# A change to a kernel

A Trainium2 kernel in raw Bass. Each change is traced through the code before it is run; then its result is given, and at the end why.

## The inputs

From the reference program:

~~~python
kernel_name = 'mk_decoder_preln_d1_seqx_r2_c53a22'
~~~

The reference program's inputs, by name, type and shape:

~~~text
x: float32 [8, 224, 512]
ctx_1024: float32 [8, 750, 512]
mask_BxS2_bk0: bool [8, 750]
L0_attn_qkv_w: float32 [768, 512]
L0_attn_qkv_alpha: float32 [768, 1]
L0_attn_bias_q: float32 [1, 16, 1, 1]
L0_attn_bias_k: float32 [1, 16, 1, 1]
L0_attn_q_alpha: float32 [1, 16, 1, 1]
L0_attn_q_zp: float32 [1, 16, 1, 1]
L0_attn_k_alpha: float32 [1, 16, 1, 1]
L0_attn_k_zp: float32 [1, 16, 1, 1]
L0_attn_v_alpha: float32 [1, 16, 1, 1]
L0_attn_v_zp: float32 [1, 16, 1, 1]
L0_attn_attn_alpha: float32 [1, 16, 1, 1]
L0_attn_attn_zp: float32 [1, 16, 1, 1]
L0_attn_proj_w: float32 [512, 256]
L0_attn_proj_b: float32 [512]
L0_attn_proj_alpha: float32 [512, 1]
L0_xattn_Wq: float32 [512, 32]
L0_xattn_bq: float32 [32]
L0_xattn_Wk: float32 [512, 32]
L0_xattn_bk: float32 [32]
L0_xattn_Wv: float32 [512, 32]
L0_xattn_bv: float32 [32]
L0_xattn_Wout: float32 [512, 512]
L0_xattn_bout: float32 [512]
L0_ffn_gamma: float32 [512]
L0_ffn_beta: float32 [512]
L0_ffn_Wr: float32 [512, 8]
L0_ffn_br: float32 [8]
L0_ffn_W1: float32 [8, 512, 2048]
L0_ffn_b1: float32 [8, 2048]
L0_ffn_W2: float32 [8, 2048, 512]
L0_ffn_b2: float32 [8, 512]
~~~

## The kernel

This version passes the check below. Parts that the changes do not touch are left out, as marked.

~~~python
from contextlib import ExitStack
import concourse.bass as bass
from concourse import mybir
F32 = mybir.dt.float32
F16 = mybir.dt.float16
BF16 = mybir.dt.bfloat16
I32 = mybir.dt.int32
U32 = mybir.dt.uint32
U8 = mybir.dt.uint8
ALU = mybir.AluOpType
ACT = mybir.ActivationFunctionType
AX = mybir.AxisListType
EPS_LN = 1e-5
EPS_SIGMA = 1e-8
MAGIC = 12582912.0
Q4 = (-8.0, 7.0)
Q8 = (-128.0, 127.0)
MASKED = -1e-32
class Uses:
    def __init__(self, order):
        self.bank, self.nth, self.per_batch = {}, {}, {}
        for name, bank in order:
            self.bank[name] = bank
            self.nth[name] = self.per_batch.get(bank, 0)
            self.per_batch[bank] = self.nth[name] + 1
    def before(self, name, n):
        return n * self.per_batch[self.bank[name]] + self.nth[name]
    def upto(self, name, n):
        return n * self.per_batch[self.bank[name]] + self.nth[name] + 1
def decoder_layer(nc, A, out, scr):
    BATCH, SEQ, DIM = A["x"].shape
    CTX = A["ctx"].shape[1]
    O3 = A["qkv_w"].shape[0]
    CH = O3 // 3
    HEADS = A["q_alpha"].shape[1]
    HD = CH // HEADS
    PT = SEQ // 2
    TILES = BATCH * 2
    C4 = DIM // 128
    OC = O3 // 128
    XD = A["Wq"].shape[1]
    XREP = DIM // XD
    KC = 6
    KT = CTX // KC
    EXPERTS, _, FF = A["W1"].shape
    SCALE = float(HD) ** -0.5
    INV_SQRT_DIM = float(DIM) ** -0.5
    assert PT == 112 and KT == 125 and DIM == 512 and HD == 16 and XD == 32 and EXPERTS == 8
    SLOT = 128
    PICKS = 2 * BATCH * SEQ
    FFN_TILES = PICKS // SLOT + EXPERTS
    FC = FF // 128
    PIECE = C4 * 128 + DIM
    NSTAGE = 2
    EACH = 2
    ATT = 16
    STEPS = ATT + 8
    SRING, PRING = 2, 3
    CTXT_AT = {0: 0, 1: 1, 4: 2, 8: 3, 10: 4, 11: 5}
    KV_AT = {12: 0, 14: 1}
    KVN_AT, COV_AT = 16, 18
    XT_AT = {2: 0, 3: 1}
    QKV_AT = {5: 0, 6: 1, 7: 2}
    CLIP_AT, VN_AT = 8, 9
    SPLIT_AT = {9: 0, 20: 1}
    EARLY = EACH * (BATCH - 2)
    order = []
    for q in range(STEPS):
        if q < ATT:
            order.append((("s", q), q % SRING))
        if 3 <= q < ATT + 3:
            order.append((("pt", q - 3), 2 + (q - 3) % 2))
        if q in (4, 12):
            order.append((("o", q // 8), 4))
        if q in (13, 21):
            order.append((("oT", q // 8 - 1), 3))
        if q in (14, 22):
            order.append((("pj", q // 8 - 1), 2))
    order += [(u, 5) for u in (("x2T", 0), ("x2T", 1), "q2", "y", "var", "qn", ("st", 0), ("st", 1), ("st", 2), "av",
                               "hT", ("wo", 0), ("wo", 1), ("x4T", 0), ("x4T", 1), "lg")]
    order += [(("ctxT", k), 6) for k in range(KC)] + [(u, 6) for u in (("kv", 0), ("kv", 1), "kvN", "C")]
    order += [(u, 7) for u in (("xT", 0), ("xT", 1), ("qkv", 0), ("qkv", 1), ("qkv", 2), "vN")]
    U = Uses(order)
    with ExitStack() as ctx:
        def sb(name, shape, dt):
            return ctx.enter_context(nc.sbuf_tensor(name, shape, dt))
        def sem(name):
            return ctx.enter_context(nc.semaphore(name))
        B = [ctx.enter_context(nc.psum_tensor(f"bank{i}", [128, 512], F32)) for i in range(8)]
        filled = [sem(f"filled{i}") for i in range(8)]
        drained = [sem(f"drained{i}") for i in range(8)]
        ident = sb("ident", [128, 128], F32)
        ident16 = sb("ident16", [128, 128], F16)
        ones16 = sb("ones16", [128, 128], F16)
        onesf = sb("onesf", [128, 128], F32)
        tri16 = sb("tri16", [128, 128], F16)
        powm = sb("powm", [128, 2], F32)
        nmagic = sb("nmagic", [128, 1], F32)
        powh = sb("powh", [128, 2], F32)
        heads_of = sb("heads_of", [HEADS, 2, 128], F32)
        parity_i = sb("parity_i", [128, 1], I32)
        parity = sb("parity", [128, 2], F32)
        sel32 = sb("sel32", [128, XD], F32)
        headp = sb("headp", [HEADS, 8], F32)
        rchan = sb("rchan", [128, 2, 3], F32)
        chan = sb("chan", [128, 2, 8], F32)
        alpha_o = sb("alpha_o", [128, OC], F32)
        ralpha_o = sb("ralpha_o", [128, OC], F32)
        palc = sb("palc", [128, DIM // 128], F32)
        rpalc = sb("rpalc", [128, DIM // 128], F32)
        scaleA = sb("scaleA", [128, OC], F32)
        biasB = sb("biasB", [128, OC], F32)
        zpc = sb("zpc", [128, OC], F32)
        rowp = sb("rowp", [PT, 5, HEADS], F32)
        cH = sb("cH", [PT, HEADS], F32)
        ncH = sb("ncH", [PT, HEADS], F32)
        zH = sb("zH", [PT, HEADS], F32)
        nzH = sb("nzH", [PT, HEADS], F32)
        oscale = sb("oscale", [PT, HEADS], F32)
        palpha = sb("palpha", [PT, DIM], F32)
        projb = sb("projb", [PT, DIM], F32)
        boutb = sb("boutb", [PT, DIM], F32)
# ... lines 123 to 143 left out
        WORK_WORDS = 9220
        class Region:
            def __init__(self, whole):
                self.whole, self.at = whole, 0
            def take(self, parts, n, dt=F32):
                words = n if dt in (F32, I32, U32) else (n + 1) // 2
                t = self.whole[0:parts, self.at:self.at + words]
                self.at += words
                assert self.at <= self.whole.shape[1], self.at
                return t if dt == F32 else t.bitcast(dt)
        lent = Region(w_exp[:, 1].rearrange("p a f n -> p (a f n)").bitcast(F32))
        ctx_in = lent.take(KT, KC * DIM).rearrange("p (k c) -> p k c", k=KC)
        ctxT = lent.take(128, C4 * CTX).rearrange("p (c k) -> p c k", c=C4)
        x_in = lent.take(PT, 2 * DIM).rearrange("p (j c) -> p j c", j=2)
        xn = lent.take(PT, 2 * DIM).rearrange("p (j c) -> p j c", j=2)
        xh = lent.take(128, C4 * SEQ, F16).rearrange("p (c t) -> p c t", c=C4)
        xl = lent.take(128, C4 * SEQ, F16).rearrange("p (c t) -> p c t", c=C4)
        kvT = lent.take(2 * XD, CTX)
        raw_at, q_at = lent.at, KC * DIM
        uq = lent.take(128, OC * SEQ).rearrange("p (o t) -> p o t", o=OC)
        Pb = lent.take(128, PRING * 2 * SEQ).rearrange("p (r h t) -> p r h t", r=PRING, h=2)
        Eb = lent.take(128, PRING * 2 * SEQ).rearrange("p (r h t) -> p r h t", r=PRING, h=2)
        x2n = lent.take(PT, 2 * DIM).rearrange("p (j c) -> p j c", j=2)
        x2T = lent.take(128, C4 * SEQ).rearrange("p (c t) -> p c t", c=C4)
        o32 = lent.take(PT, CH)
        oT = lent.take(128, CH // 128 * PT).rearrange("p (c t) -> p c t", c=CH // 128)
        work = sb("work", [128, WORK_WORDS], F32)
        own = Region(work[:, :])
# ... lines 172 to 180 left out
        def tokens_last(region):
            return region.take(128, 2 * SEQ, F16).rearrange("p (o t) -> p o t", o=2)
        def tokens_first(region):
            return region.take(PT, 2 * CH, F16).rearrange("p (j c) -> p j c", j=2)
# ... lines 185 to 207 left out
        ssa = own.take(PT, ATT * 2).rearrange("p (q h) -> p q h", h=2)
        ra = own.take(PT, ATT * 2).rearrange("p (q h) -> p q h", h=2)
        lg = own.take(PT, 2 * EXPERTS).rearrange("p (j e) -> p j e", j=2)
        mlg = own.take(PT, 2)
        pe8 = own.take(PT, 2 * EXPERTS).rearrange("p (j e) -> p j e", j=2)
        psum8 = own.take(PT, 2)
        pr8 = own.take(PT, 2)
        prob = own.take(PT, 2 * EXPERTS).rearrange("p (j e) -> p j e", j=2)
        top8 = own.take(PT, 16).rearrange("p (j e) -> p j e", j=2)
        idx8 = own.take(PT, 16, U32).rearrange("p (j e) -> p j e", j=2)
        idxf = own.take(PT, 4).rearrange("p (j e) -> p j e", j=2)
        prep = Region(lent.whole[:, raw_at:])
        qkv_raw = prep.take(128, OC * DIM).rearrange("p (t c) -> p t c", t=OC)
        wout_raw = prep.take(128, XREP * XD // 128 * DIM).rearrange("p (t c) -> p t c", t=DIM // 128)
        proj_raw = prep.take(128, DIM // 128 * CH).rearrange("p (t c) -> p t c", t=DIM // 128)
        prep2 = Region(lent.whole[:, q_at:q_at + C4 * CTX])
        qkv_int = prep2.take(128, OC * DIM, F16).rearrange("p (t c) -> p t c", t=OC)
        proj_int = prep2.take(128, DIM // 128 * CH).rearrange("p (t c) -> p t c", t=DIM // 128)
        ffn = Region(work[:, :])
        xg = ffn.take(128, 2 * DIM, F16)
        xgT = ffn.take(128, 8 * 128, F16).rearrange("p (c t) -> p c t", c=8)
        h32 = ffn.take(128, 2 * 512).rearrange("p (r n) -> p r n", r=2)
        hTh = ffn.take(128, FC * 128, F16).rearrange("p (f t) -> p f t", f=FC)
        hTl = ffn.take(128, FC * 128, F16).rearrange("p (f t) -> p f t", f=FC)
        ysb = ffn.take(128, DIM)
        marks = ffn.take(PT, TILES * EXPERTS, F16)
        cum = [ffn.take(PT, TILES * EXPERTS).rearrange("p (t e) -> p t e", t=TILES) for _ in range(2)]
        cnt = ffn.take(PT, TILES * EXPERTS).rearrange("p (t e) -> p t e", t=TILES)
        slot_of = ffn.take(PT, TILES * EXPERTS).rearrange("p (t e) -> p t e", t=TILES)
        prod = ffn.take(PT, TILES * 2 * EXPERTS).rearrange("p (t k e) -> p t k e", t=TILES, k=2)
        posf = ffn.take(PT, TILES * 2).rearrange("p (t k) -> p t k", t=TILES)
        tot_i = ffn.take(PT, EXPERTS, I32)
        tl = ffn.take(PT, EXPERTS)
        ends = [ffn.take(PT, EXPERTS) for _ in range(2)]
        base = ffn.take(PT, EXPERTS)
        base_row = ffn.take(PT, EXPERTS)
        zsel = ffn.take(EXPERTS, EXPERTS)
        zsum = ffn.take(EXPERTS, 1)
        tile_no = ffn.take(1, FFN_TILES * (EXPERTS - 1)).rearrange("p (t e) -> p t e", e=EXPERTS - 1)
        past = ffn.take(1, FFN_TILES * (EXPERTS - 1)).rearrange("p (t e) -> p t e", e=EXPERTS - 1)
        expert_f = ffn.take(1, FFN_TILES)
        b1raw = ffn.take(128, 128)
        NOUT = 2
        fin = Region(work[:, :])
        y0 = fin.take(PT, NOUT * DIM).rearrange("p (r c) -> p r c", r=NOUT)
        y1 = fin.take(PT, NOUT * DIM).rearrange("p (r c) -> p r c", r=NOUT)
        rs = fin.take(PT, NOUT * DIM).rearrange("p (r c) -> p r c", r=NOUT)
        oo = fin.take(PT, NOUT * DIM).rearrange("p (r c) -> p r c", r=NOUT)
        crow = fin.take(2 * EXPERTS, DIM)
        coefT = stage[0:2 * EXPERTS].rearrange("p s n -> p (s n)")[:, 0:TILES * PT].rearrange("p (t n) -> p t n", t=TILES)
        coef = sb("coef", [PT, TILES, 2 * EXPERTS], F32)
        ssum = sb("ssum", [PT, TILES], F32)
        pos = sb("pos", [PT, TILES, 2], U32)
        zero_at = sb("zero_at", [EXPERTS, 1], U32)
        tile_tab = sb("tile_tab", [1, EXPERTS + 1], I32)
        expert_of = sb("expert_of", [1, FFN_TILES], I32)
        b1T = sb("b1T", [128, EXPERTS * FC], F32)
        xs_back = lent.whole[0:PT, 0:TILES * DIM].bitcast(F16).rearrange("p (t c) -> p t c", t=TILES)
        loaded = sem("loaded")
        consts = sem("consts")
        prep_v = sem("prep_v")
        prep_p = sem("prep_p")
        ctx_loaded = sem("ctx_loaded")
        x_loaded = sem("x_loaded")
        stats = [sem(f"stats{k}") for k in range(4)]
        eps_added = [sem(f"eps_added{k}") for k in range(4)]
        rstd_ready = [sem(f"rstd_ready{k}") for k in range(4)]
        normed = [sem(f"normed{k}") for k in range(4)]
        xpb_ready = sem("xpb_ready")
        xh_ready = sem("xh_ready")
        kvc_ready = sem("kvc_ready")
        qkv_ready = sem("qkv_ready")
        vz_ready = sem("vz_ready")
        nb_ready = sem("nb_ready")
        exp_done = sem("exp_done")
        ra_ready = sem("ra_ready")
        affine_done = sem("affine_done")
        p_ready = sem("p_ready")
        av_done = sem("av_done")
        x1_ready = sem("x1_ready")
        x1b_ready = sem("x1b_ready")
        sg_ready = sem("sg_ready")
        diag_ready = sem("diag_ready")
        res_ready = sem("res_ready")
        xn4_ready = sem("xn4_ready")
        xsh_ready = sem("xsh_ready")
        xs_ready = sem("xs_ready")
        res_stored = sem("res_stored")
        xs_stored = sem("xs_stored")
        mlg_ready = sem("mlg_ready")
        pe_ready = sem("pe_ready")
        picked = sem("picked")
        va = sem("va")
        vb = sem("vb")
        xr_loaded = sem("xr_loaded")
        zero_filled = sem("zero_filled")
        piece_loaded = [sem(f"piece_loaded{k}") for k in range(NSTAGE)]
        high_done = sem("high_done")
        split_done = sem("split_done")
        b1_loaded = sem("b1_loaded")
        marked = sem("marked")
        routed = sem("routed")
        back_loaded = sem("back_loaded")
        scattered = sem("scattered")
        xg_loaded = sem("xg_loaded")
        xT_filled = sem("xT_filled")
        xT_ready = sem("xT_ready")
        h_filled = sem("h_filled")
        relu_done = sem("relu_done")
        hh_ready = sem("hh_ready")
        hs_ready = sem("hs_ready")
        y_filled = sem("y_filled")
        y_drained = sem("y_drained")
        y_stored = sem("y_stored")
        crow_loaded = sem("crow_loaded")
        b2_loaded = sem("b2_loaded")
        coef_filled = sem("coef_filled")
# ... lines 325 to 335 left out
        VA_STEPS, VB_STEPS, VC_STEPS, VX_STEPS = 3, 2 * ATT, 12, 1
        PREP_V = 5
        CONSTS = 24
# ... lines 339 to 350 left out
        def load_piece(sp, e, f, k):
            sp.dma_start(stage[:, k, 0:C4 * 128].rearrange("p (e f c m) -> p e f c m", e=1, f=1, c=C4),
                         w1_all[:, bass.ds(e, 1), bass.ds(f, 1)]).then_inc(piece_loaded[k], 16)
            sp.dma_start(stage[:, k, C4 * 128:PIECE].unsqueeze(1).unsqueeze(1),
                         w2_all[:, bass.ds(e, 1), bass.ds(f, 1)]).then_inc(piece_loaded[k], 16)
        def row(name):
            v = A[name]
            return v.rearrange("c u -> u c") if len(v.shape) == 2 else v.rearrange("(u c) -> u c", u=1)
        def col(name):
            return A[name].rearrange("(c u) -> c u", u=1)
        def over(v, parts):
            return v.to_broadcast([parts, v.shape[1]])
        def wait_apart(eng, *waits):
            waits = [(s, eng.to_reg(value)) for s, value in waits]
            eng.wait_ge(loaded, LOADED)
            for s, value in waits:
                eng.wait_ge(s, value)
# ... lines 368 to 381 left out
            (wkv[:, :, 0:XD], A["Wk"].rearrange("(c p) d -> p c d", p=128)),
            (wkv[:, :, XD:2 * XD], A["Wv"].rearrange("(c p) d -> p c d", p=128)),
            (bkv[0:XD, :], col("bk")),
            (bkv[XD:2 * XD, :], col("bv")),
            (wq2[:, :, :], A["Wq"].rearrange("(c p) d -> p c d", p=128)),
            (bq2[:, :], col("bq")),
            (wr[:, :, :], A["Wr"].rearrange("(c p) e -> p c e", p=128)),
        ]
        for i, name in enumerate(("q_alpha", "q_zp", "k_alpha", "k_zp", "v_alpha", "v_zp", "bias_q", "bias_k")):
            loads.append((headp[:, i:i + 1], A[name].rearrange("a h b c -> h (a b c)")))
        for i, name in enumerate(("attn_alpha", "attn_zp", "v_alpha", "q_alpha", "k_alpha")):
            loads.append((rowp[:, i, :], over(A[name].rearrange(by_head), PT)))
        LOADED = 16 * len(loads)
        def splits(n):
            return not isinstance(n, int) or n < BATCH - 2
        def pipeline(eng, early, late, context, cross, project):
            def batch(n, b, first=False, last=False):
                for q in range(STEPS + 1):
                    if q < STEPS:
                        early(q, n, b)
                    if q > 0:
                        context(q - 1, n, b)
                        if not first:
                            cross(q - 1, n - 1, 1 - b)
                        if not last:
                            project(q - 1, n + 1, 1 - b)
                    if q < STEPS:
                        late(q, n, b)
            for q in range(STEPS):
                project(q, 0, 0)
            batch(0, 0, first=True)
            with eng.Fori(0, (BATCH - 2) // 2) as m:
                batch(2 * m + 1, 1)
                batch(2 * m + 2, 0)
            batch(BATCH - 1, 1, last=True)
            for q in range(STEPS):
                cross(q, BATCH - 1, 1)
        @block.sync
        def _(sp):
            for k, (dst, src) in enumerate(loads):
                with nc.allow_non_contiguous_dma(reason="small parameter vectors"):
                    sp.dma_start(dst, src).then_inc(loaded, 16)
            def load_x(n):
                sp.dma_start(x_in.unsqueeze(1), x_rows[:, bass.ds(n, 1)]).then_inc(x_loaded, 16)
            def load_ctx(n):
                sp.dma_start(ctx_in.unsqueeze(1), ctx_rows[:, bass.ds(n, 1)]).then_inc(ctx_loaded, 16)
            def load_residual(n):
                sp.dma_start(xpb.unsqueeze(1), x_rows[:, bass.ds(n, 1)]).then_inc(xr_loaded, 16)
            def store_batch(n, b):
                sp.wait_ge(res_ready, n + 1)
                sp.dma_start(res_rows[:, bass.ds(n, 1)], x1s[b].unsqueeze(1)).then_inc(res_stored, 16)
                sp.wait_ge(xs_ready, n + 1)
                sp.dma_start(xs_rows[:, bass.ds(n, 1)], xs.unsqueeze(1)).then_inc(xs_stored, 16)
            def load_early(i):
                for k in range(EACH):
                    sp.wait_ge(split_done, i)
                    load_piece(sp, 0, i + k, k)
            def batch(n, b, more_x=True, more=True, before=True):
                if more_x:
                    sp.wait_ge(normed[0], n + 2)
                    load_x(n + 2)
                if before and more:
                    load_early(EACH * (n - 1))
                if more:
                    last = ("ctxT", KC - 1)
                    sp.wait_ge(filled[U.bank[last]], U.upto(last, n))
                    load_ctx(n + 1)
                if before:
                    store_batch(n - 1, 1 - b)
                if more:
                    sp.wait_ge(x1_ready, 2 * (n + 1))
                    load_residual(n + 1)
            load_x(0)
            load_ctx(0)
            load_residual(0)
            sp.wait_ge(consts, CONSTS)
            sp.dma_start(xg_all, zeros16.unsqueeze(1).to_broadcast([SLOT, FFN_TILES + 2, 2 * DIM])).then_inc(zero_filled, 16)
            sp.wait_ge(normed[0], 1)
            load_x(1)
            batch(0, 0, before=False)
            with sp.Fori(0, (BATCH - 4) // 2) as m:
                batch(2 * m + 1, 1)
                batch(2 * m + 2, 0)
            batch(BATCH - 3, 1)
            batch(BATCH - 2, 0, more_x=False)
            batch(BATCH - 1, 1, more_x=False, more=False)
            store_batch(BATCH - 1, 1)
            for i in range(EARLY, FC, EACH):
                load_early(i)
            sp.wait_ge(res_stored, 16 * BATCH)
            sp.wait_ge(xs_stored, 16 * BATCH)
            sp.wait_ge(picked, BATCH)
            sp.dma_start(xs_back, xs_all).then_inc(back_loaded, 16)
            sp.dma_start(b1raw, A["b1"].rearrange("e (f p) -> (e f) p", p=128)).then_inc(b1_loaded, 16)
            with sp.Fori(1, EXPERTS) as e:
                with sp.Fori(0, FC // NSTAGE) as i:
                    for k in range(NSTAGE):
                        sp.wait_ge(split_done, e * FC + i * NSTAGE + k - (NSTAGE - 1))
                        load_piece(sp, e, i * NSTAGE + k, k)
            sp.wait_ge(y_stored, 16 * FFN_TILES)
            sp.dma_start(crow[EXPERTS:2 * EXPERTS, :], A["b2"]).then_inc(b2_loaded, 16)
            with sp.Fori(0, TILES // NOUT) as i:
                for r in range(NOUT):
                    sp.wait_ge(c_drained, NOUT * i)
                    sp.dma_start(rs[:, r:r + 1], res_all[:, bass.ds(NOUT * i + r, 1)]).then_inc(res_loaded[r], 16)
                for r in range(NOUT):
                    sp.wait_ge(c_drained, NOUT * i + r + 1)
                    sp.dma_start(out_all[:, bass.ds(NOUT * i + r, 1)], oo[:, r:r + 1]).then_inc(out_stored[r], 16)
            for r in range(NOUT):
                sp.wait_ge(out_stored[r], 16 * TILES // NOUT)
        @block.gpsimd
        def _(pool):
            g = nc.gpsimd
            g.memset(ident[:, :], 0.0).then_inc(consts, 1)
            g.memset(sel32[:, :], 0.0).then_inc(consts, 1)
            g.memset(ones16[:, :], 1.0).then_inc(consts, 1)
            g.memset(onesf[:, :], 1.0).then_inc(consts, 1)
            g.memset(tri16[:, :], 1.0).then_inc(consts, 1)
            g.memset(heads_of[:, :, :], 1.0).then_inc(consts, 1)
            g.memset(powm[:, :], -0.5).then_inc(consts, 1)
            g.memset(nmagic[:, :], -MAGIC).then_inc(consts, 1)
            g.memset(powh[:, :], 0.5).then_inc(consts, 1)
            g.memset(kneg[:, :], 0.0).then_inc(consts, 1)
            g.memset(kvN[:, :, 2 * XD:2 * XD + 1], 1.0).then_inc(consts, 1)
            g.iota(iota8[:, :], pattern=[[1, EXPERTS]], base=0, channel_multiplier=0,
                   allow_small_or_imprecise_dtypes=True).then_inc(consts, 1)
            g.iota(parity_i[:, :], pattern=[[1, 1]], base=0, channel_multiplier=1).then_inc(consts, 1)
            pool.wait_ge(consts, 13)
            g.memset(kneg[0:XD, :], -1.0 / CTX).then_inc(consts, 1)
            g.affine_select(out=ident[:, :], in_=ident[:, :], compare_op=ALU.not_equal, fill=1.0, base=0,
                            pattern=[[-1, 128]], channel_multiplier=1).then_inc(consts, 1)
            g.affine_select(out=tri16[:, :], in_=tri16[:, :], compare_op=ALU.is_ge, fill=0.0, base=-1,
                            pattern=[[1, 128]], channel_multiplier=-1).then_inc(consts, 1)
            g.affine_select(out=heads_of[:, :, :], in_=heads_of[:, :, :], compare_op=ALU.is_ge, fill=0.0,
                            base=0, pattern=[[128, 2], [1, 128]], channel_multiplier=-HD).then_inc(consts, 1)
            pool.wait_ge(consts, 17)
            g.affine_select(out=heads_of[:, :, :], in_=heads_of[:, :, :], compare_op=ALU.is_ge, fill=0.0,
                            base=HD - 1, pattern=[[-128, 2], [-1, 128]], channel_multiplier=HD).then_inc(consts, 1)
            for a in range(128 // XD):
                g.affine_select(out=sel32[:, :], in_=sel32[:, :], compare_op=ALU.not_equal, fill=1.0,
                                base=-XD * a, pattern=[[-1, XD]], channel_multiplier=1).then_inc(consts, 1)
                pool.wait_ge(consts, 19 + a)
            g.tensor_copy(ident16[:, :], ident[:, :]).then_inc(consts, 1)
            g.memset(zeros16, 0.0).then_inc(consts, 1)
            pool.wait_ge(loaded, LOADED)
            def rstd_of(k, n):
                wait_apart(pool, (stats[k], n + 1))
                g.tensor_scalar(ve[:, k], mv[:, k, :, 1], EPS_LN, None, ALU.add).then_inc(eps_added[k], 1)
                pool.wait_ge(eps_added[k], n + 1)
                g.tensor_tensor(rstd[:, k], ve[:, k], powm[0:PT, :], ALU.pow).then_inc(rstd_ready[k], 1)
            def split_piece(w, f, i):
                k = f % NSTAGE
                wait_apart(pool, (piece_loaded[k], 32 * i + 32))
                g.tensor_scalar(w[:, 0, f, :], stage[:, k, :], 1.0, 0.0, ALU.mult, ALU.add).then_inc(high_done, 1)
                pool.wait_ge(high_done, NSTAGE * i + k + 1)
                g.tensor_tensor(w[:, 1, f, :], stage[:, k, :], w[:, 0, f, :], ALU.subtract).then_inc(split_done, 1)
            def project(q, n, b):
                if q == 0:
                    rstd_of(0, n)
            def context(q, n, b):
                pass
            def early(q, n, b):
                if q == 1:
                    pool.wait_ge(xr_loaded, 16 * (n + 1))
                    for j in range(2):
                        last = g.tensor_tensor(xpb[:, j], xpb[:, j], projb[:, :], ALU.add)
                    last.then_inc(xpb_ready, 1)
                if q in (15, 23):
                    if q == 15:
                        pool.wait_ge(xpb_ready, n + 1)
                    u = ("pj", q // 8 - 1)
                    pool.wait_ge(drained[U.bank[u]], U.upto(u, n))
                    j = q // 8 - 1
                    g.tensor_tensor(x1s[b][:, j], x1s[b][:, j], xpb[:, j], ALU.add).then_inc(x1_ready, 1)
            def late(q, n, b):
                q -= 1
                if 0 <= q < ATT:
                    if q >= PRING:
                        u = ("pt", q - PRING)
                        pool.wait_ge(filled[U.bank[u]], U.upto(u, n))
                    wait_apart(pool, (ra_ready, n * ATT + q + 1))
                    for h in range(2):
                        H = 2 * (q % 8) + h
                        last = g.tensor_scalar(Pb[0:PT, q % PRING, h], Eb[0:PT, q % PRING, h],
                                               ra[:, q, h:h + 1], zH[:, H:H + 1], ALU.mult, ALU.add)
                    last.then_inc(affine_done, 1)
            def cross(q, n, b):
                if q == 0:
                    rstd_of(1, n)
                if q == 1:
                    pool.wait_ge(x1_ready, 2 * (n + 1))
                    for j in range(2):
                        last = g.tensor_tensor(x2[:, j], x1s[b][:, j], boutb[:, :], ALU.add)
                    last.then_inc(x1b_ready, 1)
                if q == 6:
                    pool.wait_ge(drained[U.bank["var"]], U.upto("var", n))
                    g.tensor_tensor(sg, vr, powh[0:PT, :], ALU.pow).then_inc(sg_ready, 1)
                if q == 16:
                    rstd_of(2, n)
                if q == 17:
                    rstd_of(3, n)
                if q in SPLIT_AT and splits(n):
                    k = SPLIT_AT[q]
                    f = bass.ds(EACH * n + k, 1)
                    wait_apart(pool, (high_done, EACH * n + k + 1))
                    g.tensor_tensor(w_exp[:, 0, 1, f, :], stage[:, k:k + 1, :], w_exp[:, 0, 0, f, :],
                                    ALU.subtract).then_inc(split_done, 1)
            pipeline(pool, early, late, context, cross, project)
            for i in range(EARLY, FC):
                split_piece(w_exp[:, 0], i, i // NSTAGE)
            pool.wait_ge(picked, BATCH)
            g.iota(tile_no, pattern=[[1, FFN_TILES], [0, EXPERTS - 1]], base=0, channel_multiplier=0,
                   allow_small_or_imprecise_dtypes=True).then_inc(numbered, 1)
            pool.wait_ge(zero_filled, 16)
            pool.wait_ge(back_loaded, 16)
            pool.wait_ge(routed, 1)
# ... lines 598 to 602 left out
            def split_expert(e, place, first):
                if not first:
                    done = pool.value_load(tile_tab[0:1, bass.ds(e - 1, 1)], min_val=0, max_val=FFN_TILES)
                    wait_apart(pool, (y_filled, done))
                for f in range(FC):
                    split_piece(w_exp[:, place], f, e * (FC // NSTAGE) + f // NSTAGE)
# ... lines 609 to 623 left out
        def _(act):
# ... lines 625 to 627 left out
            def open_(u, n):
                act.wait_ge(filled[U.bank[u]], U.upto(u, n))
                return B[U.bank[u]]
            def copy_out(u, n, dst, src):
                act.wait_ge(filled[U.bank[u]], U.upto(u, n))
                s.activation(dst, src, ACT.Copy).then_inc(drained[U.bank[u]], 1)
            def project(q, n, b):
                if q in XT_AT:
                    j = XT_AT[q]
                    bank = open_(("xT", j), n)
                    s.activation(xh[:, :, j * PT:(j + 1) * PT], bank[:, 0:4 * PT].rearrange("p (c t) -> p c t", c=C4),
                                 ACT.Copy).then_inc(xh_ready, 1)
                if q in QKV_AT:
                    p = QKV_AT[q]
                    bank = open_(("qkv", p), n)
                    for o in (2 * p, 2 * p + 1):
                        last = s.activation(uq[:, o], bank[:, o % 2 * SEQ:(o % 2 + 1) * SEQ], ACT.Identity,
                                            bias=biasB[:, o:o + 1], scale=scaleA[:, o:o + 1])
                    last.then_inc(drained[7], 1)
                if q == VN_AT:
                    copy_out("vN", n, vNs[b], B[7][0:PT, 0:CH].bitcast(F16).rearrange("p (j c) -> p j c", j=2))
            def context(q, n, b):
                if q in CTXT_AT and CTXT_AT[q] % 2 == 0:
                    k = CTXT_AT[q]
                    copy_out(("ctxT", k), n, ctxT[:, :, k * KT:(k + 1) * KT],
                             B[6][:, 0:4 * KT].rearrange("p (c t) -> p c t", c=C4))
                if q in KV_AT:
                    h = KV_AT[q]
                    bank = open_(("kv", h), n)
                    s.activation(kvT[:, h * CTX // 2:(h + 1) * CTX // 2], bank[0:2 * XD, 0:CTX // 2], ACT.Identity,
                                 bias=bkv[:, 0:1], accum_out=ksum[:, h:h + 1]).then_inc(drained[6], 1)
                if q == KVN_AT:
                    copy_out("kvN", n, kvN[:, :, 0:2 * XD], B[6][0:KT, 0:KC * 2 * XD].rearrange("p (k d) -> p k d", k=KC))
            def early(q, n, b):
                if 4 <= q < ATT + 4 and q % 2 == 0:
                    u = ("pt", q - 4)
                    if q - 4 >= PRING:
                        act.wait_ge(av_done, n * ATT + q - 4 - PRING + 1)
                    bank = open_(u, n)
                    s.activation(ptb[:, (q - 4) % PRING].rearrange("p k h t -> p (k h t)"), bank[0:PT, 0:4 * PT],
                                 ACT.Identity, bias=nmagic[0:PT, 0:1]).then_inc(drained[U.bank[u]], 1)
                if q in (14, 22):
                    copy_out(("oT", q // 8 - 1), n, oT, B[3][:, 0:2 * PT].rearrange("p (c t) -> p c t", c=2))
            def late(q, n, b):
                if q < ATT:
# ... lines 673 to 677 left out
                    for h in range(2):
                        H = 2 * (q % 8) + h
# ... lines 680 to 722 left out
            def load_xg(i):
                act.dma_start(xg.unsqueeze(1), xg_all[:, bass.ds(i, 1)]).then_inc(xg_loaded, 16)
# ... lines 725 to 747 left out
        def _(pe):
            t = nc.tensor
            def close(mm, u):
                mm.then_inc(filled[U.bank[u]], 1)
            def open_(u, n):
                pe.wait_ge(drained[U.bank[u]], U.before(u, n))
                return B[U.bank[u]]
# ... lines 755 to 776 left out
            def project(q, n, b):
                if q in XT_AT:
                    j = XT_AT[q]
                    if j == 0:
                        pe.wait_ge(normed[0], n + 1)
                    bank = open_(("xT", j), n)
                    for c in range(C4):
                        last = t.transpose(bank[:, c * PT:(c + 1) * PT], xn[:, j, c * 128:(c + 1) * 128], ident[0:PT, 0:PT])
                    close(last, ("xT", j))
                if q in QKV_AT:
                    p = QKV_AT[q]
                    bank = open_(("qkv", p), n)
                    for o in (2 * p, 2 * p + 1):
                        for c in range(C4):
                            for part in (xh, xl):
                                last = t.matmul(bank[:, o % 2 * SEQ:(o % 2 + 1) * SEQ], wT[:, c, o * 128:(o + 1) * 128],
                                                part[:, c], start=(c == 0 and part is xh), stop=(c == C4 - 1 and part is xl))
                    close(last, ("qkv", p))
                if q == VN_AT:
                    pe.wait_ge(qkv_ready, n + 1)
                    bank = open_("vN", n)
                    for j in range(2):
                        for o in range(2):
                            last = t.transpose(bank[0:PT, :].bitcast(F16)[:, j * CH + o * 128:j * CH + (o + 1) * 128],
                                               vTs[b][:, o, j * PT:(j + 1) * PT], ident16[:, :])
                    close(last, "vN")
            def context(q, n, b):
                if q in CTXT_AT:
                    k = CTXT_AT[q]
                    if k == 0:
                        pe.wait_ge(ctx_loaded, 16 * (n + 1))
                    bank = open_(("ctxT", k), n)
                    for c in range(C4):
                        last = t.transpose(bank[:, c * KT:(c + 1) * KT], ctx_in[:, k, c * 128:(c + 1) * 128],
                                           ident[0:KT, 0:KT])
                    close(last, ("ctxT", k))
                if q in KV_AT:
                    h = KV_AT[q]
                    bank = open_(("kv", h), n)
                    for c in range(C4):
                        last = t.matmul(bank[0:2 * XD, 0:CTX // 2], wkv[:, c, :],
                                        ctxT[:, c, h * CTX // 2:(h + 1) * CTX // 2], start=(c == 0), stop=(c == C4 - 1))
                    close(last, ("kv", h))
                if q == KVN_AT:
                    wait_apart(pe, (drained[6], U.before("kvN", n)), (kvc_ready, n + 1))
                    for k in range(KC):
                        last = t.transpose(B[6][0:KT, k * 2 * XD:(k + 1) * 2 * XD], kvT[:, k * KT:(k + 1) * KT],
                                           ident[0:2 * XD, 0:2 * XD])
                    close(last, "kvN")
                if q == COV_AT:
                    bank = open_("C", n)
                    for k in range(KC):
                        last = t.matmul(bank[0:XD, 0:XD], kvN[:, k, 0:XD], kvN[:, k, 0:XD], start=(k == 0), stop=(k == KC - 1))
                    close(last, "C")
            def early(q, n, b):
                pass
            def late(q, n, b):
# ... lines 834 to 851 left out
                if 4 <= q < ATT + 4:
# ... lines 853 to 859 left out
                    for h in range(2):
                        H = 2 * (r % 8) + h
# ... lines 862 to 886 left out
            def cross(q, n, b):
                if q in (2, 3):
                    j = q - 2
                    if j == 0:
                        pe.wait_ge(normed[1], n + 1)
                    bank = open_(("x2T", j), n)
                    for c in range(C4):
# ... lines 894 to 963 left out
            def transpose_xg(i):
                pe.wait_ge(xg_loaded, 16 * (i + 1))
                pe.wait_ge(xT_ready, i)
                for c in range(8):
                    last = t.transpose(B[4][:, :].bitcast(F16)[:, c * 128:(c + 1) * 128], xg[:, c * 128:(c + 1) * 128], ident16[:, :])
                last.then_inc(xT_filled, 1)
# ... lines 970 to 1005 left out
        def _(dve):
            v = nc.vector
            class Chain:
                def __init__(self, s, n, per_batch):
                    self.s, self.base, self.k = s, n * per_batch, 0
                def __call__(self, ins, plain=False):
                    self.k += 1
                    ins.then_inc(self.s, 1)
                    if plain:
                        wait_apart(dve, (self.s, self.base + self.k))
                    else:
                        dve.wait_ge(self.s, self.base + self.k)
            prep = sem("prep_chain")
            chained = [0]
            def link(ins):
                chained[0] += 1
                ins.then_inc(prep, 1)
                dve.wait_ge(prep, chained[0])
            dve.wait_ge(loaded, LOADED)
            dve.wait_ge(consts, CONSTS)
# ... lines 1026 to 1029 left out
                last = v.tensor_scalar(qkv_raw[:, t], qkv_raw[:, t], ralpha_o[:, t:t + 1], Q4[0], ALU.mult, ALU.max)
            link(last)
            link(v.tensor_scalar(qkv_raw, qkv_raw, Q4[1], MAGIC, ALU.min, ALU.add))
            v.tensor_scalar(qkv_int, qkv_raw, -MAGIC, None, ALU.add).then_inc(prep_v, 1)
            for t in range(DIM // 128):
                last = v.tensor_scalar(proj_raw[:, t], proj_raw[:, t], rpalc[:, t:t + 1], Q4[0], ALU.mult, ALU.max)
            link(last)
            link(v.tensor_scalar(proj_raw, proj_raw, Q4[1], MAGIC, ALU.min, ALU.add))
            v.tensor_scalar(proj_int, proj_raw, -MAGIC, None, ALU.add).then_inc(prep_v, 1)
            dve.wait_ge(prep_p, 1)
            v.tensor_copy(chan[:, :, :], B[0][:, 0:16].rearrange("p (c i) -> p c i", c=2)).then_inc(prep_v, 1)
            dve.wait_ge(prep_v, 4)
            link(v.reciprocal(rchan[:, :, :], chan[:, :, 0:6:2]))
            for i in range(3):
                o = slice(2 * i, 2 * i + 2)
                v.tensor_tensor(scaleA[:, o], alpha_o[:, o], rchan[:, :, i], ALU.mult)
                link(v.tensor_scalar(zpc[:, o], chan[:, :, 2 * i + 1], MAGIC, -MAGIC, ALU.add, ALU.add))
                if i < 2:
                    link(v.tensor_tensor(biasB[:, o], chan[:, :, 6 + i], rchan[:, :, i], ALU.mult))
                    link(v.tensor_tensor(biasB[:, o], biasB[:, o], zpc[:, o], ALU.add))
                else:
                    link(v.tensor_copy(biasB[:, o], zpc[:, o]))
            link(v.tensor_scalar(parity_i[:, :], parity_i[:, :], 4, 1, ALU.logical_shift_right, ALU.bitwise_and))
            link(v.tensor_copy(parity[:, 1:2], parity_i[:, :]))
            link(v.tensor_scalar(parity[:, 0:1], parity[:, 1:2], -1.0, 1.0, ALU.mult, ALU.add))
            link(v.tensor_tensor(cH[:, :], rowp[:, 3], rowp[:, 4], ALU.mult))
            link(v.tensor_scalar(cH[:, :], cH[:, :], SCALE, None, ALU.mult))
            link(v.tensor_scalar(ncH[:, :], cH[:, :], -1.0, None, ALU.mult))
            link(v.tensor_scalar(zH[:, :], rowp[:, 1], MAGIC, None, ALU.add))
            link(v.tensor_scalar(nzH[:, :], zH[:, :], -1.0, MAGIC, ALU.mult, ALU.add))
            link(v.tensor_tensor(oscale[:, :], rowp[:, 0], rowp[:, 2], ALU.mult))
            dve.wait_ge(prep_p, 3)
            link(v.tensor_scalar(mbias[:, :], B[1][0:KT, 0:BATCH * KC], MASKED, None, ALU.mult))
            link(v.tensor_copy(woutS[:, :], B[2][0:XD, :]))
            dve.wait_ge(prep_p, 4)
            for c in range(C4):
                link(v.tensor_copy(wT[:, c], B[3 + c][:, :].bitcast(F16)[:, 0:O3]))
            dve.wait_ge(prep_p, 5)
            link(v.tensor_copy(wpT[:, 0], B[7][:, :]))
            v.tensor_copy(wpT[:, 1], B[0][:, :]).then_inc(prep_v, 1)
            def stats_of(k, n, link, src):
                for j in range(2):
                    last = v.bn_stats(st6[:, k, j], src[:, j])
                link(last, plain=True)
                for j in range(2):
                    last = v.bn_aggr(mv[:, k, j], st6[:, k, j])
                last.then_inc(stats[k], 1)
            def norm(k, n, dst, src):
                dve.wait_ge(rstd_ready[k], n + 1)
                for j in range(2):
                    last = v.tensor_scalar(dst[:, j], src[:, j], mv[:, k, j, 0:1], rstd[:, k, j:j + 1],
                                           ALU.subtract, ALU.mult)
                last.then_inc(normed[k], 1)
            def open_(u, n):
                dve.wait_ge(filled[U.bank[u]], U.upto(u, n))
                return B[U.bank[u]]
            chains = {}
            def project(q, n, b):
                if q == 0:
                    chains["va"] = Chain(va, n, VA_STEPS)
                    dve.wait_ge(x_loaded, 16 * (n + 1))
                    stats_of(0, n, chains["va"], x_in)
                link = chains["va"]
                if q == 1:
                    norm(0, n, xn, x_in)
                if q in XT_AT:
                    j = XT_AT[q]
                    dve.wait_ge(xh_ready, 2 * n + j + 1)
                    t = slice(j * PT, (j + 1) * PT)
                    v.tensor_tensor(xl[:, :, t], B[7][:, 0:4 * PT].rearrange("p (c t) -> p c t", c=C4), xh[:, :, t],
                                    ALU.subtract).then_inc(drained[7], 1)
                if q == CLIP_AT:
                    dve.wait_ge(drained[7], U.upto(("qkv", 2), n))
                    link(v.tensor_scalar(uq, uq, Q4[0], Q4[1], ALU.max, ALU.min))
                    link(v.tensor_scalar(uq, uq, MAGIC, -MAGIC, ALU.add, ALU.add))
                    for o in range(2):
                        for e, dst in enumerate((qes[b], qos[b])):
                            v.tensor_scalar(dst[:, o], uq[:, o], zpc[:, o:o + 1], parity[:, e:e + 1], ALU.subtract, ALU.mult)
                        v.tensor_scalar(kTs[b][:, o], uq[:, 2 + o], zpc[:, 2 + o:3 + o], None, ALU.subtract)
                        last = v.tensor_scalar(vTs[b][:, o], uq[:, 4 + o], zpc[:, 4 + o:5 + o], None, ALU.subtract)
                    last.then_inc(qkv_ready, 1)
                if q == VN_AT + 1:
                    dve.wait_ge(drained[7], U.upto("vN", n))
                    for j in range(2):
                        last = v.tensor_tensor(vzs[b][:, j].rearrange("p (h d) -> p h d", d=HD),
                                               vNs[b][:, j].rearrange("p (h d) -> p h d", d=HD),
                                               nzH[:, :].unsqueeze(2).to_broadcast([PT, HEADS, HD]), ALU.mult)
                    last.then_inc(vz_ready, 1)
                    assert link.k == VA_STEPS, link.k
            def context(q, n, b):
                if q in CTXT_AT and CTXT_AT[q] % 2 == 1:
                    k = CTXT_AT[q]
                    bank = open_(("ctxT", k), n)
                    v.tensor_copy(ctxT[:, :, k * KT:(k + 1) * KT],
                                  bank[:, 0:4 * KT].rearrange("p (c t) -> p c t", c=C4)).then_inc(drained[6], 1)
                if q == KVN_AT - 1:
                    dve.wait_ge(drained[6], U.upto(("kv", 1), n))
                    Chain(vx, n, VX_STEPS)(v.scalar_tensor_tensor(kshift, ksum[:, 0:1], ksum[:, 1:2], kneg[:, :], ALU.add, ALU.mult))
                    v.tensor_scalar(kvT, kvT, kshift[:, 0:1], None, ALU.add).then_inc(kvc_ready, 1)
                if q == COV_AT:
                    v.tensor_copy(covC, open_("C", n)[0:XD, 0:XD]).then_inc(drained[6], 1)
            def early(q, n, b):
                if q == 0:
                    chains["vb"] = Chain(vb, n, VB_STEPS)
                if 4 <= q < ATT + 4 and q % 2 == 1:
                    u = ("pt", q - 4)
                    if q - 4 >= PRING:
                        dve.wait_ge(av_done, n * ATT + q - 4 - PRING + 1)
                    bank = open_(u, n)
                    v.tensor_scalar(ptb[:, (q - 4) % PRING].rearrange("p k h t -> p (k h t)"), bank[0:PT, 0:4 * PT],
                                    -MAGIC, None, ALU.add).then_inc(drained[U.bank[u]], 1)
                if 2 <= q < ATT + 2:
                    dve.wait_ge(affine_done, n * ATT + q - 2 + 1)
                    P = Pb[0:PT, (q - 2) % PRING]
                    v.tensor_scalar(P, P, MAGIC + Q8[0], MAGIC + Q8[1], ALU.max, ALU.min).then_inc(p_ready, 1)
                if q in (12, 20):
                    bank = open_(("o", q // 8 - 1), n)
                    v.tensor_tensor(o32.rearrange("p (h d) -> p h d", d=HD),
                                    bank[0:PT, 0:CH].rearrange("p (h d) -> p h d", d=HD),
                                    oscale[:, :].unsqueeze(2).to_broadcast([PT, HEADS, HD]),
                                    ALU.mult).then_inc(drained[4], 1)
                if q in (15, 23):
# ... lines 1152 to 1156 left out
            def late(q, n, b):
                link = chains["vb"]
                if 1 <= q < ATT + 1:
                    H = slice(2 * ((q - 1) % 8), 2 * ((q - 1) % 8) + 2)
# ... lines 1161 to 1164 left out
                if q < ATT:
                    bank = open_(("s", q), n)
                    H = slice(2 * (q % 8), 2 * (q % 8) + 2)
# ... lines 1168 to 1171 left out
            def cross(q, n, b):
                if q == 0:
                    chains["vc"] = Chain(vc, n, VC_STEPS)
                    dve.wait_ge(x1_ready, 2 * (n + 1))
                    stats_of(1, n, chains["vc"], x1s[b])
                link = chains["vc"]
                if q == 1:
                    norm(1, n, x2n, x1s[b])
# ... lines 1180 to 1212 left out
                if q == 17:
                    norm(2, n, x2n, x2)
                    dve.wait_ge(normed[2], n + 1)
                    stats_of(3, n, link, x2n)
                    for j in range(2):
                        last = v.tensor_tensor(x1s[b][:, j], x2[:, j], x2n[:, j], ALU.add)
                    last.then_inc(res_ready, 1)
                if q == 18:
                    norm(3, n, x2n, x2n)
                    dve.wait_ge(normed[3], n + 1)
                    for j in range(2):
                        last = v.tensor_tensor(x2n[:, j], x2n[:, j], gammab[:, :], ALU.mult)
# ... lines 1225 to 1262 left out
            def link(ins, plain=False):
                routing[0] += 1
                ins.then_inc(route, 1)
                if plain:
                    wait_apart(dve, (route, routing[0]))
                else:
                    dve.wait_ge(route, routing[0])
# ... lines 1270 to 1321 left out
            def drain_xT(i):
                dve.wait_ge(xT_filled, i + 1)
                v.tensor_copy(xgT, B[4][:, :].bitcast(F16).rearrange("p (c t) -> p c t", c=8)).then_inc(xT_ready, 1)
# ... lines 1325 to 1348 left out
_INS = {
# ... lines 1350 to 1360 left out
def kernel(**inputs):
# ... lines 1362 to 1367 left out
    for short, name in _INS.items():
        a = _np.ascontiguousarray(inputs[name])
        arrays[f"in_{short}_dram"] = a
        args[short] = nc.dram_tensor(f"in_{short}_dram", a.shape, _mybir.dt.from_np(a.dtype), kind="ExternalInput").ap()
# ... lines 1372 to 1380 left out
    scr = {k: nc.dram_tensor(f"scr_{k}", shape, dt, kind="Internal").ap() for k, (shape, dt) in scratch.items()}
    out = nc.dram_tensor("out_0_dram", (tokens, dim), _mybir.dt.float32, kind="ExternalOutput").ap()
# ... lines 1383 to 1386 left out
~~~

## The check

Each version is built for the chip and then run in the instruction-level simulator with its race detector on. The run must end, and the outputs must be finite and agree with the reference within bounds. A version can fail by a data race, a semaphore race, a deadlock, NaN or inf, wrong values, a read of memory that it has not written, or a refusal by the build. The simulator fills memory that was never written with NaN and refuses most reads of bytes that still belong to an earlier tile.

## Change 1, to the kernel above

~~~diff
--- before.py
+++ after.py
@@ -59,9 +59,10 @@
     CTXT_AT = {0: 0, 1: 1, 4: 2, 8: 3, 10: 4, 11: 5}
     KV_AT = {12: 0, 14: 1}
     KVN_AT, COV_AT = 16, 18
-    XT_AT = {2: 0, 3: 1}
-    QKV_AT = {5: 0, 6: 1, 7: 2}
-    CLIP_AT, VN_AT = 8, 9
+    LN_AT = 13
+    XT_AT = {15: 0, 16: 1}
+    QKV_AT = {17: 0, 19: 1, 20: 2}
+    CLIP_AT, VN_AT = 21, 22
     SPLIT_AT = {9: 0, 20: 1}
     EARLY = EACH * (BATCH - 2)
     order = []
@@ -263,6 +264,7 @@
         expert_of = sb("expert_of", [1, FFN_TILES], I32)
         b1T = sb("b1T", [128, EXPERTS * FC], F32)
         xs_back = lent.whole[0:PT, 0:TILES * DIM].bitcast(F16).rearrange("p (t c) -> p t c", t=TILES)
+        print("left", nc.sbuf_bytes_remaining, own.at, ffn.at, fin.at, lent.at, raw_at, q_at, prep.at)
         loaded = sem("loaded")
         consts = sem("consts")
         prep_v = sem("prep_v")
@@ -536,7 +538,7 @@
                 pool.wait_ge(high_done, NSTAGE * i + k + 1)
                 g.tensor_tensor(w[:, 1, f, :], stage[:, k, :], w[:, 0, f, :], ALU.subtract).then_inc(split_done, 1)
             def project(q, n, b):
-                if q == 0:
+                if q == LN_AT:
                     rstd_of(0, n)
             def context(q, n, b):
                 pass
@@ -1085,12 +1087,12 @@
                 return B[U.bank[u]]
             chains = {}
             def project(q, n, b):
-                if q == 0:
+                if q == LN_AT:
                     chains["va"] = Chain(va, n, VA_STEPS)
                     dve.wait_ge(x_loaded, 16 * (n + 1))
                     stats_of(0, n, chains["va"], x_in)
-                link = chains["va"]
-                if q == 1:
+                link = chains.get("va")
+                if q == LN_AT + 1:
                     norm(0, n, xn, x_in)
                 if q in XT_AT:
                     j = XT_AT[q]
~~~

### Trace

1. The hunks in order.
   - Hunk 1 adds `LN_AT = 13` and moves the steps of `project`: `XT_AT` to 15 and 16, `QKV_AT` to 17, 19 and 20, `CLIP_AT` to 21, `VN_AT` to 22. It touches bank 7, `xn`, `xh`, `xl`, `uq`, and the times at which `normed[0]`, `xh_ready`, `qkv_ready` and `vz_ready` are raised.
   - Hunk 2 adds a `print` of allocation counters.
   - Hunk 3 moves the Pool's `rstd_of(0, n)` from step 0 to 13 (`stats[0]`, `eps_added[0]`, `rstd_ready[0]`).
   - Hunk 4 moves the Vector engine's `stats_of(0, ...)` to 13 and `norm(0, ...)` to 14, and reads the chain with `chains.get("va")`.

2. Step range. `STEPS = ATT + 8 = 24`, so `project` runs for q = 0..23. The last user is `if q == VN_AT + 1`, now q = 23, which still runs, so `vz_ready` is raised once per batch. `chains.get("va")` gives None for q = 0..12 of the first batch, and no branch there uses `link`; from 13 on it is the new chain. Its count is unchanged: one link in `stats_of`, two at `CLIP_AT`, total 3 = `VA_STEPS`. No fault.

3. The `print`. It names `own.at`, `ffn.at`, `fin.at`, `lent.at`, `raw_at`, `q_at` and `prep.at`, which are all assigned above it. `nc.sbuf_bytes_remaining` is an attribute the printed lines neither define nor contradict. It allocates nothing and emits no instruction.

4. Bank 7 order. `order` lists `xT0, xT1, qkv0, qkv1, qkv2, vN`, and the new steps 15, 16, 17, 19, 20, 22 keep that order. For n = 0 the tensor engine opens `xT0` at `drained[7] >= 0`, `xT1` at 1, `qkv0` at 2, `qkv1` at 3, `qkv2` at 4 and `vN` at 5; for n = 1 the first is 6. The increments come from the subtract into `xl` (two), the Identity activations (three) and the copy of `vN` (one), six per batch. Each fill waits for the former drain, so bank 7 stays serial.

5. Single buffers. Does later `project` work overwrite data the current batch's attention reads? The attention operands are `qes[b]`, `qos[b]`, `kTs[b]`, `vNs[b]`, `vzs[b]`; `project(q - 1, n + 1, 1 - b)` writes the other half. `xn` is rewritten by `norm(0, n+1)` after the earlier transposes: `CLIP_AT` of batch n waited for `drained[7] >= U.upto(("qkv", 2), n)`, and the matmuls behind that followed the transposes. `uq` is rewritten after a `drained[7]` chain that passes the `vN` transpose, which waits on `qkv_ready`. These close.

6. The queue of loads on SyncE depends on the same semaphore. In `batch(n, b)` there, the first lines are `sp.wait_ge(normed[0], n + 2)` and `load_x(n + 2)`, and only then `load_early(EACH * (n - 1))`, `load_ctx`, `store_batch`, `load_residual`. SyncE executes its waits in program order, so everything after that wait is held until `normed[0]` reaches n + 2. That value comes from `norm(0, n + 1)`, and `project` for batch n + 1 runs inside pipeline batch n. Before the change it came at step 1; now at step 14, called in iteration q = 15.

7. First trips. The prologue gives `normed[0] = 1` at project step 14, then `load_x(1)` goes out. In SyncE's `batch(0, 0, before=False)` the wait is `normed[0] >= 2`, met by `project(14, 1)` in iteration 15 of pipeline batch 0. `batch(0, 0, first=True)` calls no `cross`. The later SyncE items there are `load_ctx(1)` (waiting for `ctxT` 5 of batch 0, context step 11) and `load_residual(1)`, both used only in batch 1. No hold-up in batch 0.

8. Batch 1: does any engine need, before iteration 14, something SyncE issues behind `normed[0] >= 3`? SyncE's `batch(1, 1)` waits for 3, and only afterwards runs `load_early(0)`, the first `load_piece` in the program, filling `stage[:, 0]` and `stage[:, 1]` with pieces 0 and 1.
   - The Pool in pipeline batch 1 runs `cross(q - 1, 0, 0)`. At iteration 10 it is `cross(9, 0, 0)`; `SPLIT_AT` is `{9: 0, 20: 1}`, `splits(...)` is true there, so it executes `wait_apart(pool, (high_done, EACH * n + k + 1))`, i.e. `high_done >= 1`.
   - The printed Pool increments of `high_done` lie in `split_piece`, which runs only after `pipeline` returns. The first `high_done` must come from a left-out cast of `stage[:, 0]` in `cross`; to be correct that cast reads a loaded piece, hence needs `piece_loaded[0]`, raised by `load_piece` alone.

9. Following the chain round.
   - Pool at iteration 10 of batch 1 waits for `high_done >= 1`.
   - That needs piece 0, hence `load_early(0)`, hence SyncE past `normed[0] >= 3`.
   - `normed[0]` = 3 needs the Vector engine's `norm(0, 2)`, which begins with `dve.wait_ge(rstd_ready[0], 3)`.
   - `rstd_ready[0]` = 3 is raised by the Pool in `rstd_of(0, 2)`, now at `project(13, 2)`, iteration 14 of batch 1.
   - Iteration 14 follows iteration 10 in the Pool's stream. The Trainium skill describes Pool's queue as strict FIFO, so a stopped wait in iteration 10 holds iteration 14.
   The ring is closed. In the old code `rstd_of(0, 2)` stood at `project(0, 2)`, iteration 1, ahead of the wait in iteration 10, and the ring was open.

10. Is there another increment that could release it? SyncE loads no piece before `load_early(0)`: `batch(0, 0, before=False)` skips it. `normed[0]` is incremented only in `norm(0, ...)`, once per batch. For a middle batch n the same shape holds: the Pool needs `high_done >= 2(n-1) + 1` at iteration 10 while SyncE waits for n + 2. The left-out lines of ScalarE's `cross` could only make the stop earlier, on `piece_loaded` itself.

11. Weighing. The moved bank 7, chain and buffer accesses close. The wait cycle of Pool, SyncE and the Vector engine in batch 1 does not depend on any schedule and is met before anything is written to the output. The forecast is a run that stops: a deadlock.

Verdict before the run: it deadlocks (chance of passing: 4 in 100).

### Result

The version deadlocked.

~~~text
DeadlockException: Deadlock detected!
simulate(): machine quiescent with 19 timeline(s) still parked — deadlock:
  Core 0: SP waits for DVE, DVE waits for PL, PL waits for ACT, ACT waits for SP.
  The program has branches, so an instruction said to be still to come may never run.
  Core 0: SP is stuck at I-8657 (FusedRegOps, just before kernel.py:427): normed0 (Sem134) is 2 and must be >= 3. DVE I-7213 (TensorScalarPtr, kernel.py:1082) would add 1, but comes 60 instructions after I-7090, where DVE is stuck; 1 more instruction would add to it.
  Core 0: DVE is stuck at I-7090 (TensorScalarPtr, kernel.py:1146): affine_done (Sem146) is 25 and must be >= 26. PL I-580 (TensorScalarPtr, kernel.py:567) adds 1 on each pass of its loop, and PL is stuck in that loop at I-8689; 47 more instructions would add to it.
  Core 0: PL
~~~

## Trying a fix

Steps 6, 8 and 9 found it. SP is held by `sp.wait_ge(normed[0], n + 2)` (2, must be >= 3), ahead of `load_early(0)`. DVE stands 60 instructions earlier, at `affine_done` 25 of 26, because PL stopped at iteration 10; the PL, ACT details are cut.

~~~diff
--- before.py
+++ after.py
@@ -440,7 +440,4 @@
                     load_piece(sp, 0, i + k, k)
             def batch(n, b, more_x=True, more=True, before=True):
-                if more_x:
-                    sp.wait_ge(normed[0], n + 2)
-                    load_x(n + 2)
                 if before and more:
                     load_early(EACH * (n - 1))
@@ -449,4 +446,7 @@
                     sp.wait_ge(filled[U.bank[last]], U.upto(last, n))
                     load_ctx(n + 1)
+                if more_x:
+                    sp.wait_ge(normed[0], n + 2)
+                    load_x(n + 2)
                 if before:
                     store_batch(n - 1, 1 - b)
~~~

The waits of SyncE now follow the engines: pieces first, context after iteration 12, `x` after iteration 15, stores after `res_ready` at iteration 18, the residual last. Each load still waits for its old readers, and `x_in` is needed again only at iteration 14 of the next batch. No count or space changes. The remaining risk is a left-out line that relied on the early `project` steps, or a race that the deadlock hid; both look unlikely. Chance of passing: 86 in 100.

The patched version passed the check.

The run confirms that the reordered waits end and the outputs agree; the patched version was not run on a chip. It cures the fault and keeps the later `project` steps. `load_x(n + 2)` now also stands behind the waits of `load_early` and `load_ctx`, which the engines meet before `norm(0, n + 1)`. Moving `load_ctx` ahead was not tested alone.

## Why change 1 failed

The deciding rule comes from the code: SyncE runs its waits in program order, so a load must not stand behind a value that is raised only after that load has been used. Before the change `project(0, 2)` and `project(1, 2)` ran in iterations 1 and 2, ahead of the Pool's wait in iteration 10, which kept these lines safe. A chip would hang too: the Trainium skill's page on hangs names an unsatisfiable set of semaphore waits as a cause.

The trace in hindsight. The forecast of a deadlock was right. Steps 6, 8 and 9 decided it and hold: SyncE's early wait, the Pool's `high_done >= 1` in iteration 10, and `rstd_of(0, 2)` in iteration 14.

Step 8 inferred the cast of `stage[:, 0]` from left-out lines; the message supplies the missing engine, ACT, waiting for SP. The part of the message that would name the semaphores on which PL and ACT wait is cut, so `high_done` and `piece_loaded[0]` there still rest on the inference; the `affine_done` count of 25 fits a Pool stopped in iteration 10. Step 11's short list of three engines leaves it out. The Vector engine stopped earlier than the `rstd_ready[0]` wait of step 9, at `affine_done`, which hangs on the same Pool stop. The accesses closed in steps 2 to 5 also appear in the patched version, which passed.

To carry over. When a change delays the step that raises a semaphore, look at every in-order queue that waits for it, and list what that queue issues behind the wait. If the delayed step cannot be reached without one of those, directly or through the waits of other engines, the waits form a ring.
